# Pool queue: a small fill placed between the row gathers of the main edge path

A Trainium2 kernel in raw Bass, reviewed for correctness before it was run.

## The reference

~~~python
import numpy as np
import jax
import jax.numpy as jnp
def _softmax(x, axis=-1):
    return jax.nn.softmax(x, axis=axis)
def _gelu(x):
    return jax.nn.gelu(x, approximate=True)
def _silu(x):
    return jax.nn.silu(x)
def _sigmoid(x):
    return jax.nn.sigmoid(x)
def _layernorm(x, axis=-1, eps=1e-05):
    m = jnp.mean(x, axis=axis, keepdims=True)
    v = jnp.var(x, axis=axis, keepdims=True)
    return (x - m) / jnp.sqrt(v + eps)
def _scatter_add(tgt, idx, src, axis=0):
    return tgt.at[idx].add(src)
def _segment_sum(src, seg, n):
    return jax.ops.segment_sum(src, seg, n)
kernel_name = 'mk_gnn_resnorm_d1_gnn_r8_23a17b'
def setup_inputs(seed: int=0):
    np.random.seed(seed)
    _w = jnp.asarray
    def _rec_inputs():
        import jax
        import jax.numpy as jnp
        _gk = jax.random.key(seed)
        x = -0.000202 + 1 * jax.random.normal(jax.random.fold_in(_gk, 1), (12500, 160), jnp.float32)
        src = jax.random.randint(jax.random.fold_in(_gk, 2), (400000,), 0, 12500, jnp.int32)
        dst = jax.random.randint(jax.random.fold_in(_gk, 3), (400000,), 0, 12500, jnp.int32)
        _o = jnp.argsort(dst, stable=True)
        src = src[_o]
        dst = dst[_o]
        edge_attr_4 = 0.0012443 + 1.0001 * jax.random.normal(jax.random.fold_in(_gk, 12), (400000, 4), jnp.float32)
        edge_attr_64 = 0.000127647 + 1.00004 * jax.random.normal(jax.random.fold_in(_gk, 13), (400000, 64), jnp.float32)
        node_vec1 = jax.random.uniform(jax.random.fold_in(_gk, 14), (12500, 1), jnp.float32, 0.0, 1)
        return (x, src, dst, edge_attr_4, edge_attr_64, node_vec1)
    x, src, dst, edge_attr_4, edge_attr_64, node_vec1 = _rec_inputs()
    def _L0_gnn_setup():
        import jax, jax.numpy as jnp
        import numpy as np
        N, E = (5000, 80000)
        S_IN, V_IN = (64, 32)
        S_MID, V_MID = (96, 128)
        S_OUT, V_OUT = (96, 32)
        R = 64
        FC_HID = 64
        W_NUMEL = 64 + 64 + 32 + 32 + 32
        NUM_NEIGHBORS = 16.0
        def _inv(d):
            return 1.0 / jnp.sqrt(jnp.float32(d))
        def _forward(node_features, node_attr, edge_attr, edge_scalars, lin1_ws, lin1_wv, fc_w1, fc_w2, sc_ws, sc_wv, lin2_ws, lin2_wv, edge_src, edge_dst):
            n = node_features.shape[0]
            s = node_features[:, :S_IN]
            v = node_features[:, S_IN:].reshape(n, V_IN, 3)
            a = node_attr
            sc_s = s @ sc_ws * a * _inv(S_IN)
            sc_v = jnp.einsum('nci,cd->ndi', v, sc_wv) * a[:, :, None] * _inv(V_IN)
            h_s = s @ lin1_ws * a * _inv(S_IN)
            h_v = jnp.einsum('nci,cd->ndi', v, lin1_wv) * a[:, :, None] * _inv(V_IN)
            hid = jax.nn.silu(edge_scalars @ fc_w1 * _inv(R))
            w = hid @ fc_w2 * _inv(FC_HID)
            w1, w2, w3, w4, w5 = jnp.split(w, [64, 128, 160, 192], axis=-1)
            es = h_s[edge_src]
            ev = h_v[edge_src]
            e0 = edge_attr[:, :1]
            e1 = edge_attr[:, 1:4]
            m_s1 = w1 * es * e0
            m_s2 = w4 * jnp.einsum('eci,ei->ec', ev, e1) * _inv(3)
            m_v1 = (w2 * es)[:, :, None] * e1[:, None, :]
            m_v2 = w3[:, :, None] * ev * e0[:, :, None]
            m_v3 = w5[:, :, None] * jnp.cross(ev, e1[:, None, :]) * _inv(2)
            mid_s = jnp.concatenate([m_s1, m_s2], axis=-1)
            mid_v = jnp.concatenate([m_v1, m_v2, m_v3], axis=1)
            inv_nn = 1.0 / jnp.sqrt(jnp.float32(NUM_NEIGHBORS))
            agg_s = jax.ops.segment_sum(mid_s, edge_dst, num_segments=n) * inv_nn
            agg_v = jax.ops.segment_sum(mid_v, edge_dst, num_segments=n) * inv_nn
            o_s = agg_s @ lin2_ws * a * _inv(S_MID)
            o_v = jnp.einsum('nci,cd->ndi', agg_v, lin2_wv) * a[:, :, None] * _inv(V_MID)
            pre_s = sc_s + o_s
            pre_v = sc_v + o_v
            scalars = jax.nn.silu(pre_s[:, :64])
            gates = jax.nn.sigmoid(pre_s[:, 64:96])
            gated = gates[:, :, None] * pre_v
            return jnp.concatenate([scalars, gated.reshape(n, 3 * V_OUT)], axis=-1)
        key = jax.random.key(seed)
        ks = jax.random.split(key, 13)
        return {'node_features': jax.random.normal(ks[0], (N, S_IN + 3 * V_IN), jnp.float32), 'node_attr': jnp.ones((N, 1), jnp.float32), 'edge_src': jax.random.randint(ks[1], (E,), 0, N), 'edge_dst': jax.random.randint(ks[2], (E,), 0, N), 'edge_attr': jax.random.normal(ks[3], (E, 4), jnp.float32), 'edge_scalars': jax.random.normal(ks[4], (E, R), jnp.float32), 'lin1_ws': jax.random.normal(ks[5], (S_IN, S_IN), jnp.float32), 'lin1_wv': jax.random.normal(ks[6], (V_IN, V_IN), jnp.float32), 'fc_w1': jax.random.normal(ks[7], (R, FC_HID), jnp.float32), 'fc_w2': jax.random.normal(ks[8], (FC_HID, W_NUMEL), jnp.float32), 'sc_ws': jax.random.normal(ks[9], (S_IN, S_OUT), jnp.float32), 'sc_wv': jax.random.normal(ks[10], (V_IN, V_OUT), jnp.float32), 'lin2_ws': jax.random.normal(ks[11], (S_MID, S_OUT), jnp.float32), 'lin2_wv': jax.random.normal(ks[12], (V_MID, V_OUT), jnp.float32)}
    _L0_gnn_all = _L0_gnn_setup()
    _L0_gnn_in = {k: v for k, v in _L0_gnn_all.items() if k in ('lin1_ws', 'lin1_wv', 'fc_w1', 'fc_w2', 'sc_ws', 'sc_wv', 'lin2_ws', 'lin2_wv')}
    del _L0_gnn_all
    return {'x': x, 'src': src, 'dst': dst, 'edge_attr_4': edge_attr_4, 'edge_attr_64': edge_attr_64, 'node_vec1': node_vec1, 'L0_gnn_lin1_ws': _L0_gnn_in['lin1_ws'], 'L0_gnn_lin1_wv': _L0_gnn_in['lin1_wv'], 'L0_gnn_fc_w1': _L0_gnn_in['fc_w1'], 'L0_gnn_fc_w2': _L0_gnn_in['fc_w2'], 'L0_gnn_sc_ws': _L0_gnn_in['sc_ws'], 'L0_gnn_sc_wv': _L0_gnn_in['sc_wv'], 'L0_gnn_lin2_ws': _L0_gnn_in['lin2_ws'], 'L0_gnn_lin2_wv': _L0_gnn_in['lin2_wv']}
def reference(x, src, dst, edge_attr_4, edge_attr_64, node_vec1, L0_gnn_lin1_ws, L0_gnn_lin1_wv, L0_gnn_fc_w1, L0_gnn_fc_w2, L0_gnn_sc_ws, L0_gnn_sc_wv, L0_gnn_lin2_ws, L0_gnn_lin2_wv):
    import jax
    import jax.numpy as jnp
    def _L0_gnn_ref(node_features, node_attr, edge_src, edge_dst, edge_attr, edge_scalars, lin1_ws, lin1_wv, fc_w1, fc_w2, sc_ws, sc_wv, lin2_ws, lin2_wv):
        import jax, jax.numpy as jnp
        import numpy as np
        N, E = (5000, 80000)
        S_IN, V_IN = (64, 32)
        S_MID, V_MID = (96, 128)
        S_OUT, V_OUT = (96, 32)
        R = 64
        FC_HID = 64
        W_NUMEL = 64 + 64 + 32 + 32 + 32
        NUM_NEIGHBORS = 16.0
        def _inv(d):
            return 1.0 / jnp.sqrt(jnp.float32(d))
        def _forward(node_features, node_attr, edge_attr, edge_scalars, lin1_ws, lin1_wv, fc_w1, fc_w2, sc_ws, sc_wv, lin2_ws, lin2_wv, edge_src, edge_dst):
            n = node_features.shape[0]
            s = node_features[:, :S_IN]
            v = node_features[:, S_IN:].reshape(n, V_IN, 3)
            a = node_attr
            sc_s = s @ sc_ws * a * _inv(S_IN)
            sc_v = jnp.einsum('nci,cd->ndi', v, sc_wv) * a[:, :, None] * _inv(V_IN)
            h_s = s @ lin1_ws * a * _inv(S_IN)
            h_v = jnp.einsum('nci,cd->ndi', v, lin1_wv) * a[:, :, None] * _inv(V_IN)
            hid = jax.nn.silu(edge_scalars @ fc_w1 * _inv(R))
            w = hid @ fc_w2 * _inv(FC_HID)
            w1, w2, w3, w4, w5 = jnp.split(w, [64, 128, 160, 192], axis=-1)
            es = h_s[edge_src]
            ev = h_v[edge_src]
            e0 = edge_attr[:, :1]
            e1 = edge_attr[:, 1:4]
            m_s1 = w1 * es * e0
            m_s2 = w4 * jnp.einsum('eci,ei->ec', ev, e1) * _inv(3)
            m_v1 = (w2 * es)[:, :, None] * e1[:, None, :]
            m_v2 = w3[:, :, None] * ev * e0[:, :, None]
            m_v3 = w5[:, :, None] * jnp.cross(ev, e1[:, None, :]) * _inv(2)
            mid_s = jnp.concatenate([m_s1, m_s2], axis=-1)
            mid_v = jnp.concatenate([m_v1, m_v2, m_v3], axis=1)
            inv_nn = 1.0 / jnp.sqrt(jnp.float32(NUM_NEIGHBORS))
            agg_s = jax.ops.segment_sum(mid_s, edge_dst, num_segments=n) * inv_nn
            agg_v = jax.ops.segment_sum(mid_v, edge_dst, num_segments=n) * inv_nn
            o_s = agg_s @ lin2_ws * a * _inv(S_MID)
            o_v = jnp.einsum('nci,cd->ndi', agg_v, lin2_wv) * a[:, :, None] * _inv(V_MID)
            pre_s = sc_s + o_s
            pre_v = sc_v + o_v
            scalars = jax.nn.silu(pre_s[:, :64])
            gates = jax.nn.sigmoid(pre_s[:, 64:96])
            gated = gates[:, :, None] * pre_v
            return jnp.concatenate([scalars, gated.reshape(n, 3 * V_OUT)], axis=-1)
        return _forward(node_features, node_attr, edge_attr, edge_scalars, lin1_ws, lin1_wv, fc_w1, fc_w2, sc_ws, sc_wv, lin2_ws, lin2_wv, edge_src, edge_dst)
    x = _layernorm(x + _L0_gnn_ref(x, node_vec1, src, dst, edge_attr_4, edge_attr_64, L0_gnn_lin1_ws, L0_gnn_lin1_wv, L0_gnn_fc_w1, L0_gnn_fc_w2, L0_gnn_sc_ws, L0_gnn_sc_wv, L0_gnn_lin2_ws, L0_gnn_lin2_wv), axis=-1)
    return x
_drawn_inputs = setup_inputs
def setup_inputs(seed=0):
    import zlib
    import numpy as np
    out = dict(_drawn_inputs(seed))
    spreads = {}
    factors = {}
    for name, (base, spread) in spreads.items():
        noise = np.random.default_rng([zlib.crc32(name.encode()), seed]).standard_normal(out[name].shape)
        drawn = base * np.exp(spread * noise) if base else spread * noise
        out[name] = jnp.asarray(drawn.astype(out[name].dtype))
    for name, factor in factors.items():
        out[name] = (out[name] * factor).astype(out[name].dtype)
    return out
~~~

## The kernel before

This version passed the check below.

Parts that the change does not touch are left out, as marked.

~~~python
from contextlib import ExitStack
import numpy as np
import concourse.bass as bass
from concourse import mybir
F32 = mybir.dt.float32
I32 = mybir.dt.int32
ALU = mybir.AluOpType
ACT = mybir.ActivationFunctionType
AX = mybir.AxisListType
ds = bass.ds
P = 128
N, E = 12500, 400000
S, V, HID = 64, 32, 64
F = S + 3 * V
SO = S + V
WN = 2 * S + 3 * V
PW = 14 * V
K4 = 4
AW = F
TW = AW - P
EPS = 1e-5
TILES = 3128
EP = TILES * P
QT = 4
QUADS = TILES // QT
W = 32
W8 = 8
CHECKS = 9
RING = 8
ROUNDS = QUADS // RING
REST = QUADS - ROUNDS * RING
GROUP = 2
QE = QT * P
CH = QE // 2
# ... lines 35 to 39 left out
NBLK = (N + P - 1) // P
REAL = -(-E // P)
LAST_REAL = REAL - (QUADS - 1) * QT
EARLY_QUAD = QUADS - 2
assert 0 < LAST_REAL <= QT and REST == 6 and ROUNDS == NBLK - 1
LASTN = N - (NBLK - 1) * P
CB = 4
AGG_ROWS = 99 * P
SPARE = N + W
W_ORDER = [(64, 64), (192, 32), (160, 32), (128, 32), (0, 64)]
B5X, B4Z, B2A, B5Y, B2B, B4X, B5Z, B4Y, B3X, B1A = 0, 1, 2, 3, 4, 5, 6, 8, 9, 12
PICK = [(B3X, 1), (B2A, 1), (B5X, 2), (B5X, 1)]
CHUNKS = K4 * F // P
C_W = HID ** -0.5 * 16.0 ** -0.5
C_S = C_W * SO ** -0.5
C_V = C_W * P ** -0.5
# ... lines 56 to 82 left out
def setup_block(nc, io, m):
    with ExitStack() as ctx:
        def sb(name, shape, dt=F32):
            return ctx.enter_context(nc.sbuf_tensor(name, shape, dt))
        def sem(name):
            return ctx.enter_context(nc.semaphore(name))
        SLOTS = 4
# ... lines 90 to 119 left out
        psh = [ctx.enter_context(nc.psum_tensor(f"psh{i}", [P, 2, 512], F32)) for i in range(2)]
        psp = ctx.enter_context(nc.psum_tensor("psp", [P, 512], F32))
        psa = ctx.enter_context(nc.psum_tensor("psa", [P, 512], F32))
        psf = ctx.enter_context(nc.psum_tensor("psf", [P, 512], F32))
# ... lines 124 to 166 left out
        def _(sp):
# ... lines 168 to 192 left out
            sp.wait_ge(m.es_loaded, 16)
        @block.gpsimd
        def _(pool):
            nc.gpsimd.iota(iot[:], pattern=[[1, P]], base=0, channel_multiplier=-1).then_inc(s_iota, 1)
            nc.gpsimd.iota(iotp[:, 0, :], pattern=[[0, P // W8], [1, W8]], base=0, channel_multiplier=0).then_inc(s_iota, 1)
            nc.gpsimd.iota(iotp[:, 1, :], pattern=[[0, K4], [1, K4], [0, W8]], base=0, channel_multiplier=0).then_inc(s_iota, 1)
            nc.gpsimd.iota(iotk[:], pattern=[[1, K4]], base=0, channel_multiplier=0).then_inc(s_iota, 1)
            nc.gpsimd.iota(iotw[:], pattern=[[1, W]], base=0, channel_multiplier=0).then_inc(s_iota, 1)
            nc.gpsimd.iota(iotr[:], pattern=[[P, ROUNDS - 1]], base=P, channel_multiplier=0).then_inc(s_iota, 1)
            nc.gpsimd.iota(m.spare[:], pattern=[[1, 1]], base=SPARE, channel_multiplier=1).then_inc(s_iota, 1)
        @block.vector
        def _(dve):
# ... lines 205 to 255 left out
                    last = nc.vector.tensor_scalar(axis(chunk[:, SO:2 * SO], r, to), l2v[r, part, :], scale, None, ALU.mult)
            then(last)
            dve.wait_ge(s_dst, 32)
            nc.vector.tensor_copy(m.base[:], m.dst[0:1, 0:TILES:QT])
            nc.vector.tensor_tensor(m.local[:], m.dst[:], tbase[:], ALU.subtract)
            for j in range(QT):
                r = slice(W * j, W * j + W)
                nc.vector.tensor_tensor(m.off[r, :, 0], tbase[r, j:TILES:QT], tbase[r, 0:TILES:QT], ALU.subtract)
                nc.vector.tensor_tensor(m.off[r, 1:QUADS, 1], tbase[r, j:TILES - QT:QT], tbase[r, QT:TILES:QT], ALU.subtract)
            nc.vector.memset(m.off[:, 0:1, 1], -1e6)
            nc.vector.tensor_tensor(delta[:], tbase[:, QT:TILES:QT], tbase[:, 0:TILES - QT:QT], ALU.subtract)
            nc.vector.tensor_tensor(fence[:], tbase[:, (2 * RING + 1) * QT:TILES:RING * QT], iotr[:], ALU.subtract)
            then(nc.vector.tensor_tensor(
                after[:].rearrange("p (q t) -> p q t", t=QT), m.dst[:, 0:TILES - QT].rearrange("p (q t) -> p q t", t=QT),
                tbase[:, QT:TILES:QT].unsqueeze(2).to_broadcast([P, QUADS - 1, QT]), ALU.subtract))
            nc.vector.tensor_reduce(ext[:, 0:1], m.local[:], AX.X, ALU.max)
            nc.vector.tensor_reduce(ext[:, 1:2], m.local[:], AX.X, ALU.min)
            nc.vector.tensor_reduce(ext[:, 2:3], m.off[:, :, 0], AX.X, ALU.max)
            nc.vector.tensor_reduce(ext[:, 3:4], m.off[:, :, 0], AX.X, ALU.min)
            nc.vector.tensor_reduce(ext[:, 4:5], delta[:], AX.X, ALU.max)
            nc.vector.tensor_reduce(ext[:, 5:6], delta[:], AX.X, ALU.min)
            nc.vector.tensor_reduce(ext[:, 7:8], fence[:], AX.X, ALU.min)
            then(nc.vector.tensor_reduce(ext[:, 6:7], after[:], AX.X, ALU.max))
            def check(n, value, limit, op):
                return nc.vector.tensor_scalar(bad[:, n:n + 1], value, float(limit), None, op)
            check(0, ext[:, 0:1], W8 - 1, ALU.is_gt)
            check(1, ext[:, 1:2], 0, ALU.is_lt)
            check(2, ext[:, 2:3], W - W8, ALU.is_gt)
            check(3, ext[:, 3:4], 0, ALU.is_lt)
            check(4, ext[:, 4:5], W, ALU.is_gt)
            check(5, ext[:, 5:6], 1, ALU.is_lt)
            check(6, ext[:, 6:7], 0, ALU.is_gt)
            check(8, ext[:, 7:8], 0, ALU.is_lt)
            nc.vector.tensor_copy(place[:, 0:1], tbase[:, 0:1])
            nc.vector.tensor_copy(place[:, 2:3], tbase[:, EARLY_QUAD * QT:EARLY_QUAD * QT + 1])
            then(nc.vector.tensor_copy(place[:, 1:2], tbase[:, TILES - QT:TILES - QT + 1]))
            nc.vector.tensor_scalar(place[:, 0:1], place[:, 0:1], 0.0, None, ALU.is_gt)
            nc.vector.tensor_scalar(place[:, 2:3], place[:, 2:3], float((NBLK - 1) * P), None, ALU.is_lt)
            then(nc.vector.tensor_scalar(place[:, 1:2], place[:, 1:2], float(N - W), None, ALU.is_lt))
            nc.vector.tensor_reduce(bad[:, 7:8], place[:], AX.X, ALU.max).then_inc(s_bad, 1)
            dve.wait_ge(s_badn, 1)
            then(nc.vector.tensor_reduce(badn[:], psf[0:1, 0:CHECKS], AX.X, ALU.add))
            then(nc.vector.tensor_copy(m.misses[:], badn[:]))
        @block.tensor
        def _(pe):
            pe.wait_ge(s_id, 1)
            pe.wait_ge(s_node, 32)
            nc.tensor.transpose(psa[:, 0:NBLK], arow[:], m.ident[0:NBLK, 0:NBLK]).then_inc(s_at, 1)
            pe.wait_ge(s_row, 1)
            for n in range(2):
                ins = nc.tensor.matmul(psp[:, n:n + 1], rowp[:, n, :], ones[0:1, 0:1], start=True, stop=True)
            ins.then_inc(s_place, 1)
            pe.wait_ge(s_lw, 1)
            def out_of(c, b):
                return psh[c % 2][:, b // 2, F * (b % 2):F * (b % 2) + F]
            def chunk(c, i, widths, arrived, free):
                pe.wait_ge(s_xin[c], arrived)
                for v in range(len(widths) // 2):
                    if free:
                        pe.wait_ge(s_hcp, CB * (SLOTS * i + c - 2) + 2 * v + 2)
                    for b in (2 * v, 2 * v + 1):
                        nc.tensor.matmul(out_of(c, b)[0:widths[b], 0:P], xa[:, c, b * P:b * P + widths[b]], lw1[:], start=True,
                                         stop=True)
                    r = slice(S * v, S * v + S)
                    both = psh[c % 2][:, v, 0:2 * F].rearrange("p (b f) -> p b f", f=F)[:, :, P:F]
                    nc.tensor.matmul(both, xz[r, c, :], lw1z[r, :], start=True, stop=True).then_inc(s_hps, 2)
            for c in range(SLOTS):
                chunk(c, 0, [P] * CB, 32, c >= 2)
            with pe.Fori(1, rounds) as i:
                for c in range(SLOTS):
                    chunk(c, i, [P] * CB, 32 * (i + 1), True)
            chunk(0, rounds, [P, LASTN], 32 * rounds + 32, True)
            pe.wait_ge(s_bad, 1)
            nc.tensor.matmul(psf[0:1, 0:CHECKS], ones[:, 0:1], bad[:], start=True, stop=True).then_inc(s_badn, 1)
        @block.scalar
        def _(act):
            for dst, src in loads:
                act.dma_start(dst, src).then_inc(s_w, 16)
            act.wait_ge(s_fc, 1)
            for dst, src in late:
                act.dma_start(dst, src).then_inc(s_w, 16)
            act.dma_start(m.es[:], io["esP"][:, 0:2 * CH]).then_inc(m.es_loaded, 16)
            act.wait_ge(s_a, 1)
            def chunk(c, i, first):
                if not first:
                    act.wait_ge(s_hout[c], 16 * i)
                at = SLOTS * i + c
                for b in range(CB):
                    if b % 2 == 0:
                        act.wait_ge(s_hps, CB * at + b + 2)
                        act.sem_inc(s_tick, 1)
                    nc.scalar.activation(hrow[:, c, b, :], psh[c % 2][:, b // 2, F * (b % 2):F * (b % 2) + F], ACT.Copy,
                                         scale=m.a[:, ds(at * CB + b, 1)]).then_inc(s_hcp, 1)
                act.wait_ge(s_hcp, CB * (at + 1))
                act.dma_start(m.h[ds(at * (CB * P), CB * P), :].rearrange("(b p) f -> p b f", p=P),
                              hrow[:, c, :, :]).then_inc(s_hout[c], 16)
            for c in range(SLOTS):
                chunk(c, 0, True)
            with act.Fori(1, rounds) as i:
                for c in range(SLOTS):
                    chunk(c, i, False)
            act.wait_ge(s_hout[0], 16 * rounds)
            done = CB * chunks
            for b, width in enumerate([P, LASTN]):
                act.wait_ge(s_hps, done + 2)
                nc.scalar.activation(hrow[0:width, 0, b, :], psh[0][0:width, 0, F * b:F * b + F], ACT.Copy,
                                     scale=m.a[0:width, done + b:done + b + 1]).then_inc(s_hcp, 1)
            act.wait_ge(s_hcp, done + 2)
            act.dma_start(m.h[done * P:done * P + P, :], hrow[:, 0, 0, :]).then_inc(s_hout[0], 16)
            act.dma_start(m.h[done * P + P:N, :], hrow[0:LASTN, 0, 1, :]).then_inc(s_hout[0], 16)
def edge_block(nc, io, m):
    with ExitStack() as ctx:
        def sb(name, shape, dt=F32):
            return ctx.enter_context(nc.sbuf_tensor(name, shape, dt))
        def sem(name):
            return ctx.enter_context(nc.semaphore(name))
        es, es_loaded = m.es, m.es_loaded
        hid = sb("hid", [P, 2 * CH])
        idx = sb("idx", [P, 1], I32)
        rows = sb("rows", [P, RING * QT, F])
        prod = sb("prod", [P, 2, QT, PW])
        hot = sb("hot", [P, 2, 2 * QT, W8])
        sel = sb("sel", [P, 2, QT, K4, W8])
        tsum = sb("tsum", [P, 2, PW])
        shifts = sb("shifts", [P, 2, 2, K4, W])
        aggsb = sb("aggsb", [P, 2, AW])
        ag = sb("nag", [P, K4 * AW])
        xr = sb("nxr", [P, F])
        xs = sb("nxs", [S, P])
        xv = sb("nxv", [3 * V, P])
        turned = sb("turned", [P, CHUNKS, P])
        act_s = sb("act_s", [P, S])
        tanh_g = sb("tanh_g", [P, V])
        vec_s = sb("vec_s", [P, 3 * V])
        gate = sb("gate", [P, V])
        y = sb("y", [P, F])
        yn = sb("yn", [P, F])
        stats = sb("stats", [P, 6])
        aggr = sb("aggr", [P, 2])
        rstd = sb("rstd", [P, 1])
        dstrow = sb("dstrow", [P, P], I32)
        same = sb("same", [P, P])
        before = sb("before", [P, P])
        nbefore = sb("nbefore", [P, 2])
        rowf = sb("rowf", [P, 2])
        row = sb("row", [P, 1], I32)
        gsel = sb("gsel", [P, K4, P])
        gsum = sb("gsum", [P, K4 * AW])
        psw = [ctx.enter_context(nc.psum_tensor(f"psw{b}", [P, QT, 256], F32)) for b in range(2)]
        psx = ctx.enter_context(nc.psum_tensor("psx", [P, 2 * CH], F32))
        pst = [ctx.enter_context(nc.psum_tensor(f"pst_e{b}", [P, 512], F32)) for b in range(2)]
        psg = ctx.enter_context(nc.psum_tensor("psg", [P, 512], F32))
        e4_loaded = sem("e4_loaded")
        hid_summed = sem("hid_summed")
        hid_ready = sem("hid_ready")
        w_ready = sem("w_ready")
        loads_seen = sem("loads_seen")
        stores_seen = sem("stores_seen")
        rows_loaded = [sem(f"rows_loaded{u}") for u in range(RING)]
        pad_cleared = sem("pad_cleared")
        hot_ready = sem("hot_ready")
        prod_ready = sem("prod_ready")
        shifts_ready = sem("shifts_ready")
        tiles_summed = sem("tiles_summed")
        tsum_copied = sem("tsum_copied")
        quad_summed = sem("quad_summed")
        agg_copied = sem("agg_copied")
        agg_stored = [sem(f"agg_stored{b}") for b in range(2)]
        n_in = [sem(f"n_in{c}") for c in range(3)]
        n_turned = sem("n_turned")
        n_freed = sem("n_freed")
        n_lin = sem("n_lin")
        n_gate = sem("n_gate")
        n_mul = sem("n_mul")
        n_res = sem("n_res")
        n_stats = sem("n_stats")
        n_aggr = sem("n_aggr")
        n_var = sem("n_var")
        n_std = sem("n_std")
        n_rstd = sem("n_rstd")
        n_norm = sem("n_norm")
        n_out = sem("n_out")
        n_tick = sem("n_tick")
        g_zero = sem("g_zero")
        g_cleared = sem("g_cleared")
        g_es = sem("g_es")
        g_dst = sem("g_dst")
        g_hid = sem("g_hid")
        g_act = sem("g_act")
        g_w = sem("g_w")
        g_idx = sem("g_idx")
        g_seen = sem("g_seen")
        g_rows = sem("g_rows")
        g_prod = sem("g_prod")
        g_step = sem("g_step")
        g_row = sem("g_row")
        g_sum = sem("g_sum")
        g_copy = sem("g_copy")
        g_added = sem("g_added")
        block = ctx.enter_context(nc.Block())
        def weigh(out, w, vec, blocks, frm, axes, n):
            out = out[:, :, V * blocks[0]:V * blocks[0] + 3 * V * len(blocks)] if len(blocks) > 1 and blocks[1] - blocks[0] == 3 \
                else out[:, :, V * blocks[0]:V * blocks[0] + V * len(blocks)]
            if len(blocks) > 1 and blocks[1] - blocks[0] == 3:
                out = out.rearrange("p t (i s c) -> p t i s c", s=3, c=V)[:, :, :, 0, :]
            else:
                out = out.rearrange("p t (i c) -> p t i c", c=V)
            w_part = w[:, :, frm:frm + V].unsqueeze(2).to_broadcast([P, n, len(blocks), V])
            ev = vec[:, :, S + V * axes.start:S + V * axes.stop].rearrange("p t (i c) -> p t i c", c=V)
            return nc.vector.tensor_tensor(out, w_part, ev, ALU.mult)
        def all_products(out, w, vec, n):
            weigh(out, w, vec, (B5X, B5Y, B5Z), S, range(0, 3), n)
            weigh(out, w, vec, (B4X, B4Y), S + V, range(0, 2), n)
            weigh(out, w, vec, (B4Z,), S + V, range(2, 3), n)
            weigh(out, w, vec, (B3X, B3X + 1, B3X + 2), S + 2 * V, range(0, 3), n)
            w2 = out[:, :, V * B2A:V * B2A + 2 * S].rearrange("p t (b s c) -> p t b s c", s=2, c=V)[:, :, :, 0, :]
            halves = "p t (b c) -> p t b c"
            nc.vector.tensor_tensor(w2, w[:, :, 0:S].rearrange(halves, c=V), vec[:, :, 0:S].rearrange(halves, c=V), ALU.mult)
            return nc.vector.tensor_tensor(out[:, :, V * B1A:V * B1A + S], w[:, :, S + 3 * V:WN], vec[:, :, 0:S], ALU.mult)
        def work_bufs(o, y, yn, small, small2):
            o.y, o.yn = y, yn
            o.act_s, o.vec_s = small[:, 0:S], small[:, S:S + 3 * V]
            o.tanh_g, o.gate, o.stats, o.aggr, o.rstd = (
                small2[:, x:z] for x, z in ((0, V), (V, 2 * V), (2 * V, 2 * V + 6), (2 * V + 6, 2 * V + 8), (2 * V + 8, 2 * V + 9)))
            return o
        def input_bufs(o, sums, x_rows, x_s, x_v, turned_sums):
            o.ag, o.xr, o.xs, o.xv, o.turned = sums, x_rows, x_s, x_v, turned_sums
            return o
        def psum_bufs(o, four, last, lin):
            o.four, o.last, o.lin = four, last, lin
            return o
        main = psum_bufs(input_bufs(Shared(), ag[:], xr[:], xs[:], xv[:], turned[:]), psx[:], psx[:, 0:P], psx[:, 0:2 * SO])
        main.y, main.yn, main.act_s, main.vec_s = y[:], yn[:], act_s[:], vec_s[:]
        main.tanh_g, main.gate, main.stats, main.aggr, main.rstd = tanh_g[:], gate[:], stats[:], aggr[:], rstd[:]
        late = psum_bufs(input_bufs(Shared(), ag[:], xr[:], xs[:], xv[:], turned[:]), psx[:], psx[:, 0:P], psx[:, 0:2 * SO])
        work_bufs(late, gsum[:, 0:F], gsum[:, F:2 * F], gsum[:, 2 * F:3 * F], gsum[:, 3 * F:4 * F])
        def spare_bufs(v):
            def slots(x, z):
                return rows[:, 16 * v + x:16 * v + z, :].rearrange("p k f -> p (k f)")
            o = input_bufs(Shared(), slots(0, K4), rows[:, 16 * v + 4, :], rows[0:S, 16 * v + 5, 0:P], rows[0:3 * V, 16 * v + 6, 0:P],
                           slots(11, 15).rearrange("p (c n) -> p c n", n=P))
            work_bufs(o, rows[:, 16 * v + 7, :], rows[:, 16 * v + 8, :], rows[:, 16 * v + 9, :], rows[:, 16 * v + 10, :])
            bank = psw[v][:].rearrange("p t w -> p (t w)")
            return psum_bufs(o, bank[:, 0:512], bank[:, 512:512 + P], bank[:, 512 + P:512 + P + 2 * SO])
        spare = [spare_bufs(v) for v in range(2)]
        @block.sync
        def _(sp):
            miss = sp.value_load(m.misses[0:1, 0:1], min_val=0, max_val=CHECKS * P)
            def node_load(k, width, bufs, c, free):
                if free:
                    sp.wait_ge(n_res, k)
                sp.sem_inc(loads_seen, 1)
                nodes, r = ds(k * P, width), slice(0, width)
                sp.dma_start(bufs.ag[r, :], m.agg[nodes, :]).then_inc(n_in[c], 16)
                sp.dma_start(bufs.xr[r, :], io["x"][nodes, :]).then_inc(n_in[c], 16)
                sp.dma_start(bufs.xs[:, r], io["xT"][0:S, nodes]).then_inc(n_in[c], 16)
                sp.dma_start(bufs.xv[:, r], io["xT"][S:F, nodes]).then_inc(n_in[c], 16)
            def node_store(k, width, bufs):
                sp.wait_ge(n_norm, k + 1)
                sp.sem_inc(loads_seen, 1)
                sp.dma_start(io["out"][ds(k * P, width), :], bufs.yn[0:width, :]).then_inc(n_out, 16)
            def round_of(R, quads, loading, storing):
                if loading:
                    sp.wait_ge(agg_stored[0], 16 * ((RING // 2) * R + 1))
                    sp.sem_inc(loads_seen, 1)
                    node_load(R - 2, P, main, 0, storing)
                if quads < RING:
                    sp.wait_ge(agg_stored[1], 16 * (EARLY_QUAD // 2))
                    node_load(NBLK - 2, P, spare[0], 1, False)
                if storing and quads == RING:
                    node_store(R - 3, P, main)
            with sp.If(miss == 0):
                round_of(2, RING, True, False)
                with sp.Fori(3, ROUNDS) as R:
                    round_of(R, RING, True, True)
                round_of(ROUNDS, REST, True, True)
                for b in range(2):
                    sp.wait_ge(agg_stored[b], 16 * (QUADS // 2))
                node_load(NBLK - 1, LASTN, spare[1], 2, False)
                node_store(ROUNDS - 3, P, main)
                node_store(ROUNDS - 2, P, late)
                node_store(NBLK - 2, P, spare[0])
                node_store(NBLK - 1, LASTN, spare[1])
                sp.wait_ge(n_out, 16 * NBLK)
            with sp.Else():
                sp.wait_ge(g_zero, 1)
                with sp.Fori(0, AGG_ROWS // P) as b:
                    sp.dma_start(m.agg[ds(b * P, P), :], gsum[:]).then_inc(g_cleared, 16)
                sp.wait_ge(g_cleared, 16 * (AGG_ROWS // P))
                def tile(q, u, first):
                    if not first:
                        sp.wait_ge(g_added, 16 * (QT * q + u))
                        sp.sem_inc(loads_seen, 1)
                    h = S * (u % 2)
                    sp.dma_start(es[0:S, 0:P], io["esP"][h:h + S, ds(q * CH + P * (u // 2), P)]).then_inc(g_es, 16)
                    sp.dma_start(dstrow[:], io["dst"][ds(QT * q + u, 1), :].to_broadcast([P, P])).then_inc(g_dst, 16)
                for u in range(QT):
                    tile(0, u, u == 0)
                with sp.Fori(1, QUADS) as q:
                    for u in range(QT):
                        tile(q, u, False)
                sp.wait_ge(g_added, 16 * TILES)
                node_load(0, P, main, 0, False)
                with sp.Fori(1, NBLK - 1) as k:
                    node_store(k - 1, P, main)
                    node_load(k, P, main, 0, True)
                node_store(NBLK - 2, P, main)
                node_load(NBLK - 1, LASTN, main, 0, True)
                node_store(NBLK - 1, LASTN, main)
                sp.wait_ge(n_out, 16 * NBLK)
        @block.gpsimd
        def _(pool):
            miss = pool.value_load(m.misses[0:1, 0:1], min_val=0, max_val=CHECKS * P)
            def gather(q, j, summed):
                u = q % RING
                if summed:
                    pool.wait_ge(tiles_summed, summed)
                t = q * QT + j
                nc.gpsimd.indirect_dma_start(
                    out=rows[:, u * QT + j, :], out_offset=None, in_=m.h,
                    in_offset=bass.IndirectOffsetOnAxis(ap=m.src[:, t:t + 1], axis=0)).then_inc(rows_loaded[u], 16)
            with pool.If(miss == 0):
                for q in range(QUADS):
                    for j in range(QT if q < QUADS - 1 else LAST_REAL):
                        gather(q, j, max(0, q - 2) if j == 0 and q % GROUP == 0 and q >= GROUP else 0)
            with pool.Else():
                with pool.Fori(0, TILES) as t:
                    pool.wait_ge(g_idx, t + 1)
                    pool.sem_inc(g_seen, 1)
                    nc.gpsimd.indirect_dma_start(
                        out=rows[:, 0, :], out_offset=None, in_=m.h,
                        in_offset=bass.IndirectOffsetOnAxis(ap=idx[:, 0:1], axis=0)).then_inc(g_rows, 16)
                    pool.wait_ge(g_copy, t + 1)
                    pool.sem_inc(g_seen, 1)
                    nc.gpsimd.indirect_dma_start(
                        out=m.agg, out_offset=bass.IndirectOffsetOnAxis(ap=row[:, 0:1], axis=0),
                        in_=gsum[:], in_offset=None, compute_op=ALU.add).then_inc(g_added, 16)
        @block.scalar
        def _(act):
            miss = act.value_load(m.misses[0:1, 0:1], min_val=0, max_val=CHECKS * P)
            def load(r):
                act.dma_start(es[:], io["esP"][:, ds(r * (2 * CH), 2 * CH)]).then_inc(es_loaded, 16)
            def load_edges(q):
                tiles = slice(E4_FIRST + q * E4_PIECE, E4_FIRST + (q + 1) * E4_PIECE)
                act.dma_start(m.e4[:, tiles, :], io["e4T"][:, tiles, :]).then_inc(e4_loaded, 16)
            def activate(r, free, following):
                act.wait_ge(hid_summed, r + 1)
                if free:
                    act.wait_ge(w_ready, 2 * r)
                nc.scalar.activation(hid[:], psx[:], ACT.Silu, scale=HID ** -0.5).then_inc(hid_ready, 1)
                if following:
                    load(r + 1)
            def copy_out(q, i, b, free):
                act.wait_ge(quad_summed, q + 1)
                if free:
                    act.wait_ge(agg_stored[b], 16 * i)
                for k in range(K4):
                    r = slice(W * k, W * k + W)
                    ins = nc.scalar.activation(aggsb[r, b, :], picked(psg[r, :], k), ACT.Copy)
                ins.then_inc(agg_copied, 1)
            bases = [act.alloc_register(f"base{u}") for u in range(RING)]
            def load_bases(R, quads):
                act.load(bases[0:quads], m.base[0:1, ds(R * RING, quads)])
            def store(q, i, b, u, free):
                at = act.snap(bases[u], min_val=0, max_val=N - 1)
                act.wait_ge(agg_copied, q + 1)
                act.sem_inc(stores_seen, 1)
                if b:
                    act.wait_ge(agg_stored[0], 16 * (i + 1))
                elif free:
                    act.wait_ge(agg_stored[1], 16 * i)
                act.sem_inc(stores_seen, 1)
                act.dma_start(m.agg[ds(at, W), :].rearrange("n (k c) -> k n c", k=K4),
                              aggsb[:, b, :]).then_inc(agg_stored[b], 16)
            def copy_tiles(q, b):
                act.wait_ge(tiles_summed, q + 1)
                nc.scalar.activation(tsum[:, b, :], pst[b][:, 0:PW], ACT.Copy).then_inc(tsum_copied, 1)
            def node_copy(k, width, bufs):
                act.wait_ge(n_turned, 2 * k + 1)
                src = bufs.four.rearrange("p (c n) -> p c n", c=4)[:, :, 0:width]
                nc.scalar.activation(bufs.turned[:, 0:4, 0:width], src, ACT.Copy).then_inc(n_freed, 1)
            def node_copy_last(k, width, bufs):
                act.wait_ge(n_turned, 2 * k + 2)
                nc.scalar.activation(bufs.turned[:, 4, 0:width], bufs.last[:, 0:width], ACT.Copy).then_inc(n_freed, 1)
            def node_gates(k, width, bufs):
                r, col = slice(0, width), ds(k, 1)
                act.wait_ge(n_lin, k + 1)
                act.sem_inc(n_tick, 1)
                nc.scalar.activation(bufs.act_s[r, :], bufs.lin[r, 0:S], ACT.Silu, scale=m.a[r, col])
                nc.scalar.activation(bufs.tanh_g[r, :], bufs.lin[r, S:SO], ACT.Tanh, scale=m.ahalf[r, col])
                nc.scalar.activation(bufs.vec_s[r, :], bufs.lin[r, SO:2 * SO], ACT.Copy, scale=m.a[r, col]).then_inc(n_freed, 1)
            def node_std(k, width, bufs):
                act.wait_ge(n_var, k + 1)
                nc.scalar.activation(bufs.rstd[0:width, :], bufs.rstd[0:width, :], ACT.Sqrt).then_inc(n_std, 1)
            def round_of(R, quads, first, turning, gating, edges=False):
                rest = quads < RING
                for u in range(quads):
                    i, b = R * (RING // 2) + u // 2, u % 2
                    if b == 0 and not (rest and u == quads - 2):
                        activate(i + 1, True, not (rest and u == quads - 4))
                    if gating and u == 1:
                        node_gates(R - 3, P, main)
                    if turning and u == (3 if rest else 5):
                        node_copy(R - 2, P, main)
                    if turning and u == (4 if rest else 7):
                        node_copy_last(R - 2, P, main)
                    if rest and u == 5:
                        node_gates(R - 2, P, late)
                    if u or not first:
                        copy_out(R * RING + u - 1, i - 1 + b, 1 - b, not first or u >= 3)
                    copy_tiles(R * RING + u, b)
                    if u or not first:
                        store(R * RING + u - 1, i - 1 + b, 1 - b, (u - 1) % RING, not first or u >= 3)
                    if u == 0:
                        load_bases(R, quads)
                    if edges:
                        load_edges(u)
                    if gating and u == 6:
                        node_std(R - 3, P, main)
            with act.If(miss == 0):
                activate(0, False, True)
                round_of(0, RING, True, False, False)
                round_of(1, RING, False, False, False, True)
                round_of(2, RING, False, True, False)
                with act.Fori(3, ROUNDS) as R:
                    round_of(R, RING, False, True, True)
                round_of(ROUNDS, REST, False, True, True)
                node_copy(NBLK - 2, P, spare[0])
                copy_out(QUADS - 1, QUADS // 2 - 1, 1, True)
                store(QUADS - 1, QUADS // 2 - 1, 1, REST - 1, True)
                node_copy_last(NBLK - 2, P, spare[0])
                node_gates(NBLK - 2, P, spare[0])
                node_copy(NBLK - 1, LASTN, spare[1])
                node_copy_last(NBLK - 1, LASTN, spare[1])
                node_gates(NBLK - 1, LASTN, spare[1])
                node_std(ROUNDS - 3, P, main)
                node_std(ROUNDS - 2, P, late)
                node_std(NBLK - 2, P, spare[0])
                node_std(NBLK - 1, LASTN, spare[1])
            with act.Else():
                for q in range(E4_PIECES):
                    load_edges(q)
                with act.Fori(0, TILES) as t:
                    act.wait_ge(g_hid, t + 1)
                    nc.scalar.activation(hid[0:S, 0:P], psx[0:S, 0:P], ACT.Silu,
                                         scale=HID ** -0.5).then_inc(g_act, 1)
                    act.wait_ge(g_sum, t + 1)
                    for h, bank in enumerate(pst):
                        ins = nc.scalar.activation(gsum[:, 2 * AW * h:2 * AW * h + 2 * AW], bank[:, 0:2 * AW], ACT.Copy)
                    ins.then_inc(g_copy, 1)
                def node_all(k, width):
                    node_copy(k, width, main)
                    node_copy_last(k, width, main)
                    node_gates(k, width, main)
                    node_std(k, width, main)
                with act.Fori(0, NBLK - 1) as k:
                    node_all(k, P)
                node_all(NBLK - 1, LASTN)
        @block.vector
        def _(dve):
            miss = dve.value_load(m.misses[0:1, 0:1], min_val=0, max_val=CHECKS * P)
            def window_hits(I, u):
                tiles = ds((I * RING + u) * QT, 2 * QT)
                nc.vector.tensor_tensor(
                    hot[:, u // 2 % 2, :, :], m.win[:, 0:W8].unsqueeze(1).to_broadcast([P, 2 * QT, W8]),
                    m.local[:, tiles].unsqueeze(2).to_broadcast([P, 2 * QT, W8]), ALU.is_equal).then_inc(hot_ready, 1)
# ... lines 722 to 820 left out
            with dve.Else():
                nc.vector.memset(gsum[:], 0.0).then_inc(g_zero, 1)
                dve.wait_ge(e4_loaded, 16 * E4_PIECES)
                STEPS = 6
# ... lines 825 to 852 left out
        def _(pe):
# ... lines 854 to 897 left out
            def round_of(R, quads, first, turning, gating):
                rest = quads < RING
                for u in range(quads):
# ... lines 901 to 917 left out
                    if rest and u == 5:
                        node_lin(R - 2, P, late)
                    if u or not first:
                        combine(q - 1, 1 - b, not first or u >= 2)
                    sum_tiles(q, b)
            with pe.If(miss == 0):
# ... lines 924 to 962 left out
def build(nc, io):
    with ExitStack() as ctx:
        def sb(name, shape, dt=F32):
            return ctx.enter_context(nc.sbuf_tensor(name, shape, dt))
        m = Shared()
        m.h = nc.dram_tensor("h_table", (N, F), F32).ap()
        m.agg = nc.dram_tensor("agg_table", (AGG_ROWS, K4 * AW), F32).ap()
# ... lines 970 to 989 left out
        m.es_loaded = ctx.enter_context(nc.semaphore("es_loaded"))
        setup_block(nc, io, m)
        edge_block(nc, io, m)
def kernel(x, src, dst, edge_attr_4, edge_attr_64, node_vec1, L0_gnn_lin1_ws, L0_gnn_lin1_wv, L0_gnn_fc_w1,
# ... lines 994 to 1017 left out
    for name, a in arrays.items():
        a = np.ascontiguousarray(a)
        launch[f"in_{name}"] = a
        io[name] = nc.dram_tensor(f"in_{name}", a.shape, mybir.dt.from_np(a.dtype), kind="ExternalInput").ap()
    io["out"] = nc.dram_tensor("out", (N, F), F32, kind="ExternalOutput").ap()
# ... lines 1023 to 1025 left out
~~~

## The change

The main path issues 3125 indirect row gathers from the Pool queue, back to back apart from one wait per two quads. This version spaces them by running a short GpSimd `memset` of a private 128 by 16 tile after every gather. A new semaphore, `spaced`, chains each fill behind the one before it. The gathers, their ring slots and the consumers keep their existing protocol.

~~~diff
--- before.py
+++ after.py
@@ -392,8 +392,9 @@
         yn = sb("yn", [P, F])
         stats = sb("stats", [P, 6])
         aggr = sb("aggr", [P, 2])
         rstd = sb("rstd", [P, 1])
+        spacer = sb("spacer", [P, 16])
         dstrow = sb("dstrow", [P, P], I32)
         same = sb("same", [P, P])
         before = sb("before", [P, P])
         nbefore = sb("nbefore", [P, 2])
@@ -412,8 +413,9 @@
         loads_seen = sem("loads_seen")
         stores_seen = sem("stores_seen")
         rows_loaded = [sem(f"rows_loaded{u}") for u in range(RING)]
         pad_cleared = sem("pad_cleared")
+        spaced = sem("spaced")
         hot_ready = sem("hot_ready")
         prod_ready = sem("prod_ready")
         shifts_ready = sem("shifts_ready")
         tiles_summed = sem("tiles_summed")
@@ -577,8 +579,11 @@
             with pool.If(miss == 0):
                 for q in range(QUADS):
                     for j in range(QT if q < QUADS - 1 else LAST_REAL):
                         gather(q, j, max(0, q - 2) if j == 0 and q % GROUP == 0 and q >= GROUP else 0)
+                        if q or j:
+                            pool.wait_ge(spaced, q * QT + j)
+                        nc.gpsimd.memset(spacer[:], 0.0).then_inc(spaced, 1)
             with pool.Else():
                 with pool.Fori(0, TILES) as t:
                     pool.wait_ge(g_idx, t + 1)
                     pool.sem_inc(g_seen, 1)
~~~

## The check

The check is the build for the chip, then a run in the instruction-level simulator with its race detector on. The run must end, and the outputs must be finite and agree with the reference within bounds. The ways it can end:

A. it passes
B. a data race: two accesses to the same memory (SBUF, PSUM or DRAM) that nothing orders, a PSUM bank conflict among them
C. a semaphore race: a wait that different increments can meet, or an increment or clear that is not ordered with a wait and can change what the wait sees
D. deadlock or hang: instructions wait on each other for ever, whether the build finds the cycle, the simulator stops, or the run times out
E. NaN or inf turns up in an output or on the way
F. wrong values: finite, but they differ from the reference by more than the check allows
G. a read of memory that was never written or still holds another tile's data, or an access out of bounds
H. the build refuses the kernel: no space, an operand or instruction that the hardware rules do not allow, or a check of the builder such as low-precision accumulation
I. the chip stops the program with an error

## The review, before the run

The edit adds one SBUF tile (`spacer`), one semaphore (`spaced`), and one wait and one `memset` per gather in the `miss == 0` arm of the Pool program.

**`spacer`.** Its only accessor is `nc.gpsimd.memset(spacer[:], 0.0)`. Nothing reads it, so the only hazard is one fill overwriting another. Fill n is preceded by `pool.wait_ge(spaced, q * QT + j)`, so it starts after fill n-1 has completed. That matters because the Trainium skill ("GPSIMD Engine Reference") says consecutive Pool instructions are not a barrier between the Q7 cores. Each core would write only its own partitions anyway.

**Counts of `spaced`.** REAL = ceil(400000/128) = 3125 and QUADS = 782, so LAST_REAL = 3125 - 781·4 = 1.
- Every quad before the last issues four gathers, so at (q, j) exactly 4q + j fills have been issued, which is the value waited for.
- The last pair is q = 781, j = 0. It waits for 3124 with 3124 fills issued, and the final count is 3125.
- The first trip skips the wait through `if q or j`.
- Only Pool increments the semaphore. The increment after the one waited for belongs to the instruction behind the wait, so no other increment can satisfy it early.
- Values up to 3125 are below those already in use: `agg_stored` reaches 16·391 = 6256.

**Deadlock.** The new wait depends only on an earlier instruction of the same queue, which itself depends on nothing later. The remaining Pool wait, `tiles_summed >= q - 2` at even q, has the same value and the same place before its gather. At q = 2 it asks for 0, and at q = 4 for 2. Quads 0 to 3 are issued before that second wait, so the consumers can supply it. A later gather start slows the consumers but closes no cycle.

**Ring `rows`.** Quad q reuses the slot of q - 8. The even-q wait proves that quads up to q - 3 are summed, and odd q inherits a stronger margin than it needs. `rows_loaded[u]` still gets 16 per gather, and its consumers are unchanged. Quad 781 still issues one gather, so the padding treatment is untouched. The late reuse through `spare_bufs` is gated by `agg_stored`, which follows from the sums, so a slower Pool queue only delays it.

**SBUF layout.** `spacer` adds 64 bytes per partition and shifts `dstrow` through `gsum` by that much. The edge tiles come to about 60 KiB. The visible uses of `m` suggest roughly 110 KiB more (`e4` alone is about 49 KiB if it holds four floats per tile). This leaves room below the 208 KiB or so that is usable. A shift of 64 bytes keeps fp32 alignment and changes no start partition. The edge tiles already reuse setup memory across the block boundary, so `spacer` relies on the same ordering as `rows`, which the first gather writes without a wait.

**Semaphore supply.** The edge block holds about 59 with `es_loaded` and `spaced`, against the 256 on the core, of which some are reserved.

**Legality.** A GpSimd fill of an fp32 SBUF tile is ordinary. No PSUM operand or register-held address is involved, and the waits are constants. The Else arm uses neither new object.

**Shared port.** The Trainium skill ("SBUF — State Buffer") describes an exclusive lock between GpSimd and some VectorE instructions. A fill or a descriptor write may be delayed by it, but each holder releases at the end of its instruction, so only time is lost.

**Numerics.** No computed value depends on the fill, and no accumulation order is changed.

**Least trusted place.** The last increment, 3124 to 3125, is never waited for, so the end of the edge block must cover the last fill. The semaphore is not reused in this kernel after that block and nothing touches the tile again, so this leaves no competing access. The unrolled Pool body also grows by 3125 fills and 3124 waits, which is a length question only.

Chances: A 91%, B 2%, C 2%, D 2%, E 0.5%, F 0.5%, G 0.5%, H 1%, I 0.5%.

Forecast: A

## The result

The version passed the check. It also gave the right result on a Trainium2 chip.

## An earlier try

An earlier version of this change failed with a data race:

~~~text
RaceCondition: Single-core race (core 0)
WRITE(spacer) without proper synchronization with prior op WRITE(spacer) which is Pool instruction #14, but this WRITE is only synchronized with Pool instructions through #12.
Prior Instruction I-983 :  PL Memset out=[dt.float32@spacer_set:[[16, 128], [1, 16]]] mode=Const constant=0 
Current Instruction I-987 :  PL Memset out=[dt.float32@spacer_set:[[16, 128], [1, 16]]] mode=Const constant=0 
~~~

From that version to this one:

~~~diff
--- before.py
+++ after.py
@@ -408,18 +408,19 @@
         psg = ctx.enter_context(nc.psum_tensor("psg", [P, 512], F32))
         e4_loaded = sem("e4_loaded")
         hid_summed = sem("hid_summed")
         hid_ready = sem("hid_ready")
         w_ready = sem("w_ready")
         loads_seen = sem("loads_seen")
         stores_seen = sem("stores_seen")
         rows_loaded = [sem(f"rows_loaded{u}") for u in range(RING)]
         pad_cleared = sem("pad_cleared")
+        spaced = sem("spaced")
         hot_ready = sem("hot_ready")
         prod_ready = sem("prod_ready")
         shifts_ready = sem("shifts_ready")
         tiles_summed = sem("tiles_summed")
         tsum_copied = sem("tsum_copied")
         quad_summed = sem("quad_summed")
         agg_copied = sem("agg_copied")
         agg_stored = [sem(f"agg_stored{b}") for b in range(2)]
         n_in = [sem(f"n_in{c}") for c in range(3)]
@@ -573,19 +574,21 @@
                     pool.wait_ge(tiles_summed, summed)
                 t = q * QT + j
                 nc.gpsimd.indirect_dma_start(
                     out=rows[:, u * QT + j, :], out_offset=None, in_=m.h,
                     in_offset=bass.IndirectOffsetOnAxis(ap=m.src[:, t:t + 1], axis=0)).then_inc(rows_loaded[u], 16)
             with pool.If(miss == 0):
                 for q in range(QUADS):
                     for j in range(QT if q < QUADS - 1 else LAST_REAL):
                         gather(q, j, max(0, q - 2) if j == 0 and q % GROUP == 0 and q >= GROUP else 0)
-                        nc.gpsimd.memset(spacer[:], 0.0)
+                        if q or j:
+                            pool.wait_ge(spaced, q * QT + j)
+                        nc.gpsimd.memset(spacer[:], 0.0).then_inc(spaced, 1)
             with pool.Else():
                 with pool.Fori(0, TILES) as t:
                     pool.wait_ge(g_idx, t + 1)
                     pool.sem_inc(g_seen, 1)
                     nc.gpsimd.indirect_dma_start(
                         out=rows[:, 0, :], out_offset=None, in_=m.h,
                         in_offset=bass.IndirectOffsetOnAxis(ap=idx[:, 0:1], axis=0)).then_inc(g_rows, 16)
                     pool.wait_ge(g_copy, t + 1)
                     pool.sem_inc(g_seen, 1)
~~~

## Which parts matter

Each of these was run through the same check:

- the change without its part at lines 581 to 581 (from `with pool.Else():`) of the kernel before: passed the check

## Why

The edit adds one tile and one semaphore. The passing run and the earlier failure together show that the increment and wait on `spaced` carry it.

**Fill against fill on `spacer`.** Every trip writes the whole of the same 128 by 16 tile, so each fill is a second write to bytes the previous fill wrote. The earlier try had only `nc.gpsimd.memset(spacer[:], 0.0)`, with no increment and no wait. The tool refused it: "WRITE(spacer) without proper synchronization with prior op WRITE(spacer) which is Pool instruction #14, but this WRITE is only synchronized with Pool instructions through #12." Both instructions are Pool memsets on the same tile. Program order on the Pool queue therefore did not count as ordering between these two writes for this check, even though both write the same constant.

The passing version differs only by `spaced`, its increment and its wait. `pool.wait_ge(spaced, q * QT + j)` holds each fill until all earlier fills have completed, because the increment is attached to the fill: `.then_inc(spaced, 1)`.

**The count.** At pair (q, j), exactly 4q + j fills precede. The first pair skips the wait through `if q or j`. At (0, 1) the wait is for 1, and at (1, 0) it is for 4. QUADS is 782 and LAST_REAL is 1, so the last pair is (781, 0). It waits for 3124, and 3124 fills precede it. The short last quad does not disturb the formula, since no pair follows it.

A value one too small would leave the immediately preceding fill uncovered and should bring the same race back (not run). A value one too large would ask for the increment of the fill behind the wait, and Pool would wait for itself for ever (not run).

**No cycle with the consumers.** In Pool order the wait on `spaced` stands after a gather and before a fill, and its holder is the previous fill on the same queue, earlier in code. The holder needs nothing from a later instruction. The gathers keep their own wait, `max(0, q - 2)` at even q. It first takes effect at q = 4 with the value 2, after quads 0 to 3 have been issued.

**The row ring.** Quad q writes the slot of quad q - 8. At even q the wait proves quads through q - 3 summed, and at odd q the wait of q - 1 proves quads through q - 4. Both cover q - 8. The fill touches neither `rows` nor `rows_loaded`, so this argument is the same as before the edit.

**The allocation alone.** The run without the inserted loop lines also passed. In that version `spacer` and `spaced` are declared and unused. It shows that the extra 64 bytes per partition and the extra semaphore are accepted, and that the result does not depend on the fill. It does not separate the wait from the fill; the earlier try does that.

**What stays open.** No run shows whether the fills change the speed of the gathers. The last increment, 3124 to 3125, is never waited for. The pass shows that the check accepts this, but which instruction at the block's end covers it is not shown. Why the detector credited Pool through #12 rather than #13 is not shown either.

## On a chip

A simulator pass alone would leave open how the fills and the descriptor writing for the gathers share the port pair with VectorE, an exclusive lock described in the Trainium skill under "SBUF — State Buffer", and what that costs in time. The result reports that a Trainium2 chip gave the right output, which settles correctness for that run; no timing is shown.

## The review in hindsight

The forecast was right. The deciding step was the one on `spacer`: "Fill n is preceded by `pool.wait_ge(spaced, q * QT + j)`, so it starts after fill n-1 has completed", followed by the count that 4q + j fills precede each pair and that the last wait is 3124. The earlier failure confirms that this wait is what the check required.

One remark fits the core-to-partition mapping but does not bear on the check's rule: "Each core would write only its own partitions anyway." It reads as though the fills would be harmless without the wait. The GPSIMD page that the review cites warns about reading partitions that a different core wrote, so the remark may hold for the silicon, but the check is stricter. Its detector rejected two identical Pool memsets of the same bytes with nothing but queue order between them. The review should have kept the hardware question apart from the detector's rule; had the wait been absent, that sentence would have pointed the wrong way.

## What to carry to other kernels

When a scratch write is repeated on Pool, treat each repeat as a write after write that needs a wait or an explicit drain, even if the value is constant and nothing reads it: the detector refused exactly that between two Pool memsets. Attach an increment of one to the write, on a semaphore that nothing else increments, and wait before the next one for the number of writes already issued. Check that number at the first trip, across a trip boundary and in a short last trip.
